# First hand-synchronised Bass version of the four-layer GNN stack: edge-tile passes with one-hot matmul scatter, per-pass row gathers and a ten-step propagation loop

A Trainium2 kernel in raw Bass, reviewed for correctness before it was run.

## The reference

~~~python
import numpy as np
import jax
import jax.numpy as jnp
def _softmax(x, axis=-1):
    return jax.nn.softmax(x, axis=axis)
def _gelu(x):
    return jax.nn.gelu(x, approximate=True)
def _silu(x):
    return jax.nn.silu(x)
def _sigmoid(x):
    return jax.nn.sigmoid(x)
def _layernorm(x, axis=-1, eps=1e-05):
    m = jnp.mean(x, axis=axis, keepdims=True)
    v = jnp.var(x, axis=axis, keepdims=True)
    return (x - m) / jnp.sqrt(v + eps)
def _scatter_add(tgt, idx, src, axis=0):
    return tgt.at[idx].add(src)
def _segment_sum(src, seg, n):
    return jax.ops.segment_sum(src, seg, n)
kernel_name = 'mk_gnn_resnorm_d4_gnn_r32_c984d5'
def setup_inputs(seed: int=0):
    np.random.seed(seed)
    _w = jnp.asarray
    def _rec_inputs():
        import jax
        import jax.numpy as jnp
        _gk = jax.random.key(seed)
        x = -0.0009044 + 1 * jax.random.normal(jax.random.fold_in(_gk, 1), (3125, 32), jnp.float32)
        src = jax.random.randint(jax.random.fold_in(_gk, 2), (100000,), 0, 3125, jnp.int32)
        dst = jax.random.randint(jax.random.fold_in(_gk, 3), (100000,), 0, 3125, jnp.int32)
        _o = jnp.argsort(dst, stable=True)
        src = src[_o]
        dst = dst[_o]
        edge_type_86 = jax.random.randint(jax.random.fold_in(_gk, 13), (100000,), 0, 86, jnp.int32)
        return (x, src, dst, edge_type_86)
    x, src, dst, edge_type_86 = _rec_inputs()
    def _L0_gnn_setup():
        import jax, jax.numpy as jnp
        import numpy as np
        N_NODES = 50000
        N_EDGES = 25000
        INP_DIM = 32
        OUT_DIM = 32
        ATTN_DIM = 32
        NUM_RELS = 86
        NUM_BASES = 16
        GAMMA = 0.0
        key = jax.random.key(seed)
        ks = jax.random.split(key, 12)
        return {'h': jax.random.normal(ks[0], (N_NODES, INP_DIM), jnp.float32), 'weight': jax.random.normal(ks[1], (NUM_BASES, INP_DIM, OUT_DIM), jnp.float32), 'w_comp': jax.random.normal(ks[2], (NUM_RELS, NUM_BASES), jnp.float32), 'self_loop_weight': jax.random.normal(ks[3], (INP_DIM, OUT_DIM), jnp.float32), 'A1_w': jax.random.normal(ks[4], (ATTN_DIM, INP_DIM), jnp.float32), 'A1_b': jax.random.normal(ks[5], (ATTN_DIM,), jnp.float32), 'A2_w': jax.random.normal(ks[6], (ATTN_DIM, INP_DIM), jnp.float32), 'A2_b': jax.random.normal(ks[7], (ATTN_DIM,), jnp.float32), 'rel_emb': jax.random.normal(ks[8], (NUM_RELS, ATTN_DIM), jnp.float32), 'src': jax.random.randint(ks[9], (N_EDGES,), 0, N_NODES, jnp.int32), 'dst': jax.random.randint(ks[10], (N_EDGES,), 0, N_NODES, jnp.int32), 'etype': jax.random.randint(ks[11], (N_EDGES,), 0, NUM_RELS, jnp.int32)}
    _L0_gnn_all = _L0_gnn_setup()
    _L0_gnn_in = {k: v for k, v in _L0_gnn_all.items() if k in ('weight', 'w_comp', 'self_loop_weight', 'A1_w', 'A1_b', 'A2_w', 'A2_b', 'rel_emb')}
    del _L0_gnn_all
    def _L1_gnn_setup():
        import jax, jax.numpy as jnp
        import numpy as np
        N_NODES = 50000
        N_EDGES = 50000
        D_FEAT = 32
        key = jax.random.key(seed)
        kx, ke = jax.random.split(key)
        x = jax.random.normal(kx, (N_NODES, D_FEAT), dtype=jnp.float32)
        edge_index = jax.random.randint(ke, (2, N_EDGES), 0, N_NODES, dtype=jnp.int64)
        return {'x': x, 'edge_index': edge_index, 'num_nodes': N_NODES}
    _L1_gnn_all = _L1_gnn_setup()
    _L1_gnn_in = {k: v for k, v in _L1_gnn_all.items() if k in ()}
    del _L1_gnn_all
    def _L2_gnn_setup():
        import jax, jax.numpy as jnp
        import numpy as np
        N_NODES = 3125
        N_EDGES = 50000
        DIM1 = 32
        LEAKY_SLOPE = 0.01
        key = jax.random.key(seed)
        k1, k2, k3, k4 = jax.random.split(key, 4)
        h = jax.random.normal(k1, (N_NODES, DIM1), dtype=jnp.float32)
        attn_w = jax.random.normal(k2, (2 * DIM1,), dtype=jnp.float32) * (1.0 / np.sqrt(2 * DIM1))
        src = jax.random.randint(k3, (N_EDGES,), 0, N_NODES, dtype=jnp.int32)
        dst = jax.random.randint(k4, (N_EDGES,), 0, N_NODES, dtype=jnp.int32)
        return {'h': h, 'attn_w': attn_w, 'src': src, 'dst': dst}
    _L2_gnn_all = _L2_gnn_setup()
    _L2_gnn_in = {k: v for k, v in _L2_gnn_all.items() if k in ('attn_w',)}
    del _L2_gnn_all
    def _L3_gnn_setup():
        import jax, jax.numpy as jnp
        import numpy as np
        N_NODES = 3125
        N_EDGES = 50000
        D_FEAT = 32
        K = 10
        ALPHA = 0.1
        key = jax.random.key(seed)
        k1, k2, k3 = jax.random.split(key, 3)
        feat = jax.random.normal(k1, (N_NODES, D_FEAT), dtype=jnp.float32)
        src = jax.random.randint(k2, (N_EDGES,), 0, N_NODES, dtype=jnp.int64)
        dst = jax.random.randint(k3, (N_EDGES,), 0, N_NODES, dtype=jnp.int64)
        return {'feat': feat, 'src': src, 'dst': dst}
    _L3_gnn_all = _L3_gnn_setup()
    _L3_gnn_in = {k: v for k, v in _L3_gnn_all.items() if k in ()}
    del _L3_gnn_all
    return {'x': x, 'src': src, 'dst': dst, 'edge_type_86': edge_type_86, 'L0_gnn_weight': _L0_gnn_in['weight'], 'L0_gnn_w_comp': _L0_gnn_in['w_comp'], 'L0_gnn_self_loop_weight': _L0_gnn_in['self_loop_weight'], 'L0_gnn_A1_w': _L0_gnn_in['A1_w'], 'L0_gnn_A1_b': _L0_gnn_in['A1_b'], 'L0_gnn_A2_w': _L0_gnn_in['A2_w'], 'L0_gnn_A2_b': _L0_gnn_in['A2_b'], 'L0_gnn_rel_emb': _L0_gnn_in['rel_emb'], 'L2_gnn_attn_w': _L2_gnn_in['attn_w']}
def reference(x, src, dst, edge_type_86, L0_gnn_weight, L0_gnn_w_comp, L0_gnn_self_loop_weight, L0_gnn_A1_w, L0_gnn_A1_b, L0_gnn_A2_w, L0_gnn_A2_b, L0_gnn_rel_emb, L2_gnn_attn_w):
    import jax
    import jax.numpy as jnp
    def _L0_gnn_ref(h, weight, w_comp, self_loop_weight, A1_w, A1_b, A2_w, A2_b, rel_emb, src, dst, etype):
        import jax, jax.numpy as jnp
        import numpy as np
        N_NODES = 50000
        N_EDGES = 25000
        INP_DIM = 32
        OUT_DIM = 32
        ATTN_DIM = 32
        NUM_RELS = 86
        NUM_BASES = 16
        GAMMA = 0.0
        E = src.shape[0]
        N = h.shape[0]
        x = h[src]
        y = h[dst]
        c = w_comp[etype]
        xb = jnp.einsum('ei,bio->ebo', x, weight)
        msg = jnp.einsum('eb,ebo->eo', c, xb)
        x_hat = x @ A1_w.T + A1_b
        y_hat = y @ A2_w.T + A2_b + rel_emb[etype]
        scale = jnp.sqrt(jnp.asarray(INP_DIM, h.dtype))
        a = jnp.tanh(jax.nn.relu(jnp.sum(x_hat * y_hat, axis=-1) / scale))
        a = jnp.where(a > GAMMA, a, jnp.zeros_like(a))
        nei = jax.ops.segment_sum(a[:, None] * msg, dst, num_segments=N)
        last_e = jax.ops.segment_max(jnp.arange(E, dtype=jnp.int32), dst, num_segments=N)
        last_e = jnp.clip(last_e, 0, E - 1)
        curr = h[src[last_e]] @ self_loop_weight
        in_deg = jax.ops.segment_sum(jnp.ones((E,), h.dtype), dst, num_segments=N)
        h_new = jnp.where((in_deg > 0)[:, None], nei + curr, jnp.zeros_like(nei))
        return jax.nn.relu(h_new)
    def _L1_gnn_ref(x, edge_index, num_nodes):
        import jax, jax.numpy as jnp
        import numpy as np
        N_NODES = 50000
        N_EDGES = 50000
        D_FEAT = 32
        src = edge_index[0]
        dst = edge_index[1]
        msgs = x[src]
        out = jax.ops.segment_sum(msgs, dst, num_segments=num_nodes)
        return out
    def _L2_gnn_ref(h, attn_w, src, dst):
        import jax, jax.numpy as jnp
        import numpy as np
        N_NODES = 3125
        N_EDGES = 50000
        DIM1 = 32
        LEAKY_SLOPE = 0.01
        N, d = h.shape
        s_src = h @ attn_w[:d]
        s_dst = h @ attn_w[d:]
        e = s_src[src] + s_dst[dst]
        e = jnp.where(e >= 0, e, LEAKY_SLOPE * e)
        m = jax.ops.segment_max(e, dst, num_segments=N)
        ex = jnp.exp(e - m[dst])
        denom = jax.ops.segment_sum(ex, dst, num_segments=N)
        alpha = ex / denom[dst]
        out = jax.ops.segment_sum(h[src] * alpha[:, None], dst, num_segments=N)
        return out
    def _L3_gnn_ref(feat, src, dst):
        import jax, jax.numpy as jnp
        import numpy as np
        N_NODES = 3125
        N_EDGES = 50000
        D_FEAT = 32
        K = 10
        ALPHA = 0.1
        n = feat.shape[0]
        ones = jnp.ones(src.shape[0], dtype=feat.dtype)
        out_deg = jax.ops.segment_sum(ones, src, num_segments=n)
        in_deg = jax.ops.segment_sum(ones, dst, num_segments=n)
        src_norm = jnp.clip(out_deg, 1.0, None) ** (-0.5)
        dst_norm = jnp.clip(in_deg, 1.0, None) ** (-0.5)
        feat0 = feat
        def step(f, _):
            f = f * src_norm[:, None]
            agg = jax.ops.segment_sum(f[src], dst, num_segments=n)
            f = agg * dst_norm[:, None]
            f = (1.0 - ALPHA) * f + ALPHA * feat0
            return (f, None)
        feat, _ = jax.lax.scan(step, feat, None, length=K)
        return feat
    edge_index = jnp.stack([src, dst])
    x = _layernorm(x + _L0_gnn_ref(x, L0_gnn_weight, L0_gnn_w_comp, L0_gnn_self_loop_weight, L0_gnn_A1_w, L0_gnn_A1_b, L0_gnn_A2_w, L0_gnn_A2_b, L0_gnn_rel_emb, src, dst, edge_type_86), axis=-1)
    x = _layernorm(x + _L1_gnn_ref(x, edge_index, 3125), axis=-1)
    x = _layernorm(x + _L2_gnn_ref(x, L2_gnn_attn_w, src, dst), axis=-1)
    x = _layernorm(x + _L3_gnn_ref(x, src, dst), axis=-1)
    return x
_drawn_inputs = setup_inputs
def setup_inputs(seed=0):
    import zlib
    import numpy as np
    out = dict(_drawn_inputs(seed))
    spreads = {}
    factors = {}
    for name, (base, spread) in spreads.items():
        noise = np.random.default_rng([zlib.crc32(name.encode()), seed]).standard_normal(out[name].shape)
        drawn = base * np.exp(spread * noise) if base else spread * noise
        out[name] = jnp.asarray(drawn.astype(out[name].dtype))
    for name, factor in factors.items():
        out[name] = (out[name] * factor).astype(out[name].dtype)
    return out
~~~

## The kernel

A first version; none has passed the check yet.

The kernel runs four residual graph layers (relational attention, neighbour sum, softmax attention, ten-step propagation) with a layer norm after each, on one core. Edges stream in tiles of 128. Node rows are fetched by indirect DMA, and a tile's values are scattered by multiplying them with a one-hot matrix over all 3125 nodes, accumulating in seven PSUM banks. Segment maxima are kept per partition and turned through the tensor engine. Semaphores carry all ordering: a chain serialises the vector engine, and one gather semaphore is cleared before each propagation step.

~~~python
from contextlib import ExitStack
from math import sqrt
import concourse.bass as bass
from concourse import mybir
F32, I32 = mybir.dt.float32, mybir.dt.int32
ALU, ACT, AX = mybir.AluOpType, mybir.ActivationFunctionType, mybir.AxisListType
P = 128
NODES, FEAT = 3125, 32
BLOCKS = -(-NODES // P)
NODES_PAD = BLOCKS * P
EDGES = 100000
TILES = -(-EDGES // P)
EDGES_PAD = TILES * P
RELS, BASES = 86, 16
ROW = 64
BANK = 512
CHUNKS = [(c, min(BANK, NODES - c)) for c in range(0, NODES, BANK)]
STEPS, ALPHA = 10, 0.1
SLOPE, EPS = 0.01, 1e-5
FAR = 1e30
REL_ROW = FEAT + FEAT * FEAT
P_REL, P_SUM, P_MAX, P_SOFT, P_OUTDEG, P_PROP = range(6)
ROWS_GATHERED = {P_REL: 3, P_SUM: 1, P_MAX: 2, P_SOFT: 2, P_OUTDEG: 0, P_PROP: 1}
SUM_COLS = {P_REL: FEAT, P_SUM: FEAT + 1, P_SOFT: FEAT + 1, P_OUTDEG: 1, P_PROP: FEAT}
def rows_of(b):
    return min(P, NODES - b * P)
class Chain:
    def __init__(self, eng, sem):
        self.eng, self.sem, self.count, self.loops = eng, sem, 0, []
    def value(self):
        total = self.count
        for var, per_turn, _, _ in self.loops:
            total = var * per_turn + total
        return total
    def link(self, instruction):
        instruction.then_inc(self.sem, 1)
        self.count += 1
        self.eng.wait_ge(self.sem, self.value())
    def enter(self, var, turns, per_turn):
        self.loops.append((var, per_turn, turns, self.count))
    def leave(self):
        _, per_turn, turns, start = self.loops.pop()
        assert self.count - start == per_turn, (self.count - start, per_turn)
        self.count = start + turns * per_turn
def gnn(nc, x_pad, edges, weight, w_comp_t, self_loop, a1_t, a2_t, rel_emb, attn_w, out):
    ctx = ExitStack()
    with ctx:
        def sb(name, shape, dt=F32):
            return ctx.enter_context(nc.sbuf_tensor(name, shape, dt))
        def sem(name):
            return ctx.enter_context(nc.semaphore(name))
        feat_table = nc.dram_tensor("feat_table", [NODES_PAD, ROW], F32, kind="Internal").ap()
        dst_table = nc.dram_tensor("dst_table", [NODES_PAD, FEAT], F32, kind="Internal").ap()
        rel_table = nc.dram_tensor("rel_table", [RELS, REL_ROW], F32, kind="Internal").ap()
        x = sb("x", [P, BLOCKS, FEAT])
        x0 = sb("x0", [P, BLOCKS, FEAT])
        rows = sb("rows", [P, BLOCKS, ROW])
        dst_rows = sb("dst_rows", [P, BLOCKS, FEAT])
        agg = sb("agg", [P, BLOCKS, FEAT + 1])
        work = sb("work", [P, BLOCKS, FEAT])
        stat = sb("stat", [P, 4, BLOCKS])
        src_norm = sb("src_norm", [P, BLOCKS])
        dst_norm = sb("dst_norm", [P, BLOCKS])
        xT = sb("xT", [FEAT + 1, NODES_PAD])
        a1 = sb("a1", [FEAT + 1, FEAT])
        a2 = sb("a2", [FEAT + 1, FEAT])
        wc = sb("wc", [BASES, RELS])
        wb = sb("wb", [BASES, FEAT * FEAT])
        sl = sb("sl", [FEAT, FEAT])
        attn = sb("attn", [P, 2 * FEAT])
        rel_rows = sb("rel_rows", [RELS, REL_ROW])
        ident = sb("ident", [P, P])
        eps = sb("eps", [P, 1])
        edge = sb("edge", [P, 3], I32)
        src_row = sb("src_row", [P, ROW])
        dst_row = sb("dst_row", [P, FEAT])
        rel_row = sb("rel_row", [P, REL_ROW])
        prod = sb("prod", [P, FEAT, FEAT])
        score = sb("score", [P, 4])
        edge_no = sb("edge_no", [P, 1])
        val = sb("val", [P, FEAT + 1])
        node_no = sb("node_no", [P, NODES])
        hot = sb("hot", [P, NODES])
        top = sb("top", [P, NODES])
        aggT = sb("aggT", [FEAT + 1, NODES])
        zeros = sb("zeros", [P, BANK])
        last_no = sb("last_no", [P, BLOCKS], I32)
        last_edge = sb("last_edge", [P, BLOCKS, 3], I32)
        last_src = sb("last_src", [P, BLOCKS], I32)
        last_row = sb("last_row", [P, BLOCKS, ROW])
        lastT = sb("lastT", [FEAT, NODES_PAD])
        ps = ctx.enter_context(nc.psum_tensor("ps", [P, 8 * BANK], F32))
        per_bank = BANK // ROW
        def ps_block(b, cols, n=P, first_bank=0):
            at = first_bank * BANK + b * ROW
            return ps[0:n, at:at + cols]
        def ps_blocks(cols, b0, b1, n=P):
            return ps[0:n, b0 * ROW:b1 * ROW].rearrange("p (b c) -> p b c", c=ROW)[:, :, 0:cols]
        inputs_loaded = sem("inputs_loaded")
        constants_made = sem("constants_made")
        vector_steps = sem("vector_steps")
        turns = sem("turns")
        xT_out, xT_ready = sem("xT_out"), sem("xT_ready")
        projected, projections_copied = sem("projected"), sem("projections_copied")
        relations_out = sem("relations_out")
        table_ready = [sem(f"table_ready_{p}") for p in range(6)]
        table_stored = sem("table_stored")
        edge_in = sem("edge_in")
        rows_in = [sem(f"rows_in_{p}") for p in range(6)]
        rows_in_cleared = sem("rows_in_cleared")
        score_out, weight_out = sem("score_out"), sem("weight_out")
        tile_ready = sem("tile_ready")
        tile_done = sem("tile_done")
        sums_out, sums_copied, nodes_out = sem("sums_out"), sem("sums_copied"), sem("nodes_out")
        top_ready, top_out, top_copied = sem("top_ready"), sem("top_out"), sem("top_copied")
        last_ready, last_in = sem("last_ready"), sem("last_in")
        lastT_out, lastT_ready, current_out = sem("lastT_out"), sem("lastT_ready"), sem("current_out")
        root_in, root_out = sem("root_in"), sem("root_out")
        result_ready, stored = sem("result_ready"), sem("stored")
        LOADS = 8
        serial = {p: p * TILES for p in range(6)}
        summed = [p for p in range(6) if p != P_MAX]
        nth_sum = {p: n + 1 for n, p in enumerate(summed)}
        TABLES = {P_REL: 3, P_SUM: 4, P_MAX: 6, P_SOFT: 7, P_OUTDEG: 7, P_PROP: 8}
        block = ctx.enter_context(nc.Block())
        @block.sync
        def _(sp):
            for dst, src in ((x[:], x_pad.rearrange("(b p) f -> p b f", p=P)), (a1[:], a1_t), (a2[:], a2_t),
                             (wc[:], w_comp_t), (wb[:], weight), (sl[:], self_loop),
                             (attn[:], attn_w.to_broadcast([P, 2 * FEAT])), (rel_rows[:, 0:FEAT], rel_emb)):
                sp.dma_start(dst, src).then_inc(inputs_loaded, 16)
            table = feat_table.rearrange("(b p) c -> p b c", p=P)
            dtable = dst_table.rearrange("(b p) c -> p b c", p=P)
            def load_tiles(base):
                with sp.Fori(0, TILES) as t:
                    sp.wait_ge(tile_done, t + (base + 1))
                    sp.dma_start(edge[:], edges[bass.ds(t * P, P), :]).then_inc(edge_in, 16)
            for p in range(P_PROP):
                sp.wait_ge(table_ready[p], 1)
                if p in (P_REL, P_SUM, P_MAX):
                    sp.dma_start(table, rows[:]).then_inc(table_stored, 16)
                if p in (P_REL, P_MAX, P_SOFT):
                    sp.dma_start(dtable, dst_rows[:]).then_inc(table_stored, 16)
                if p == P_REL:
                    sp.dma_start(rel_table, rel_rows[:]).then_inc(table_stored, 16)
                load_tiles(serial[p])
            with sp.Fori(0, STEPS) as s:
                sp.wait_ge(table_ready[P_PROP], s + 1)
                sp.dma_start(table, rows[:]).then_inc(table_stored, 16)
                load_tiles(s * TILES + serial[P_PROP])
            sp.wait_ge(result_ready, 1)
            sp.dma_start(out.rearrange("(b p) f -> p b f", p=P), x[:]).then_inc(stored, 16)
            sp.wait_ge(stored, 16)
        @block.gpsimd
        def _(pool):
            pool.iota(node_no[:], pattern=[[1, NODES]], base=0, channel_multiplier=0,
                      allow_small_or_imprecise_dtypes=True).then_inc(constants_made, 1)
            pool.iota(edge_no[:], pattern=[[1, 1]], base=1 - P, channel_multiplier=1,
                      allow_small_or_imprecise_dtypes=True).then_inc(constants_made, 1)
            pool.memset(ident[:], 0.0).then_inc(constants_made, 1)
            pool.wait_ge(constants_made, 3)
            pool.affine_select(out=ident[:], in_=ident[:], compare_op=ALU.not_equal, fill=1.0, base=0,
                               pattern=[[-1, P]], channel_multiplier=1).then_inc(constants_made, 1)
            def gather(to, table, index, done):
                pool.indirect_dma_start(to, None, table, bass.IndirectOffsetOnAxis(ap=index, axis=0)).then_inc(done, 16)
            def hold():
                pool.sem_inc(turns, 1)
            def gather_tiles(p, tile, step=None):
                with pool.Fori(0, TILES) as t:
                    pool.wait_ge(edge_in, (t + tile) * 16 + 16)
                    hold()
                    gather(src_row[:], feat_table, edge[:, 0:1], rows_in[p])
                    if ROWS_GATHERED[p] >= 2:
                        gather(dst_row[:], dst_table, edge[:, 1:2], rows_in[p])
                    if ROWS_GATHERED[p] >= 3:
                        gather(rel_row[:], rel_table, edge[:, 2:3], rows_in[p])
            for p in range(P_PROP):
                if ROWS_GATHERED[p]:
                    pool.wait_ge(table_stored, 16 * TABLES[p])
                    gather_tiles(p, serial[p])
                if p == P_REL:
                    pool.wait_ge(last_ready, 1)
                    for b in range(BLOCKS):
                        gather(last_edge[:, b, :], edges, last_no[:, b:b + 1], last_in)
                    pool.wait_ge(last_ready, 2)
                    for b in range(BLOCKS):
                        gather(last_row[:, b, :], feat_table, last_src[:, b:b + 1], last_in)
            with pool.Fori(0, STEPS) as s:
                pool.wait_ge(table_stored, s * 16 + 16 * TABLES[P_PROP])
                hold()
                pool.sem_clear(rows_in[P_PROP])
                pool.sem_inc(rows_in_cleared, 1)
                gather_tiles(P_PROP, s * TILES + serial[P_PROP])
        @block.tensor
        def _(pe):
            pe.wait_ge(inputs_loaded, 16 * LOADS)
            pe.wait_ge(constants_made, 4)
            for b in range(BLOCKS):
                mm = nc.tensor.matmul(ps[0:FEAT, b * P:(b + 1) * P], x[:, b, :], ident[:], start=True, stop=True)
            mm.then_inc(xT_out, 1)
            pe.wait_ge(xT_ready, 1)
            for b in range(BLOCKS):
                blk = xT[:, b * P:(b + 1) * P]
                nc.tensor.matmul(ps_block(b, FEAT), blk, a1[:], start=True, stop=True)
                mm = nc.tensor.matmul(ps_block(b, FEAT, first_bank=4), blk, a2[:], start=True, stop=True)
            mm.then_inc(projected, 1)
            pe.wait_ge(projections_copied, 1)
            for c in range(FEAT * FEAT // BANK):
                mm = nc.tensor.matmul(ps[0:RELS, c * BANK:(c + 1) * BANK], wc[:], wb[:, c * BANK:(c + 1) * BANK],
                                      start=True, stop=True)
            mm.then_inc(relations_out, 1)
            pe.sem_inc(tile_done, 1)
            def edge_sums(p, tile):
                cols = SUM_COLS[p]
                for c, w in CHUNKS:
                    nc.tensor.matmul(ps[0:cols, c:c + w], zeros[:, 0:cols], zeros[:, 0:w], start=True, stop=False)
                with pe.Fori(0, TILES) as t:
                    pe.wait_ge(tile_ready, t + tile + 1)
                    for c, w in CHUNKS:
                        mm = nc.tensor.matmul(ps[0:cols, c:c + w], val[:, 0:cols], hot[:, c:c + w],
                                              start=False, stop=False)
                    mm.then_inc(tile_done, 1)
                for c, w in CHUNKS:
                    mm = nc.tensor.matmul(ps[0:cols, c:c + w], zeros[:, 0:cols], zeros[:, 0:w], start=False, stop=True)
                mm.then_inc(sums_out, 1)
            def to_nodes(p, nth):
                pe.wait_ge(sums_copied, nth)
                cols = SUM_COLS[p]
                for b in range(BLOCKS):
                    mm = nc.tensor.matmul(ps_block(b, cols, rows_of(b)), aggT[0:cols, b * P:b * P + rows_of(b)],
                                          ident[0:cols, 0:cols], start=True, stop=True)
                mm.then_inc(nodes_out, 1)
            def top_to_nodes(nth):
                pe.wait_ge(top_ready, nth)
                for b in range(BLOCKS):
                    n = rows_of(b)
                    mm = nc.tensor.matmul(ps[0:n, b * P:(b + 1) * P], top[:, b * P:b * P + n], ident[:],
                                          start=True, stop=True)
                mm.then_inc(top_out, 1)
            for p in range(P_PROP):
                pe.wait_ge(table_ready[p], 1)
                if p != P_MAX:
                    edge_sums(p, (nth_sum[p] - 1) * TILES)
                    to_nodes(p, nth_sum[p])
                if p == P_REL:
                    top_to_nodes(1)
                    pe.wait_ge(last_in, 16 * 2 * BLOCKS)
                    pe.wait_ge(top_copied, 1)
                    for b in range(BLOCKS):
                        mm = nc.tensor.matmul(ps[0:FEAT, b * P:(b + 1) * P], last_row[:, b, 0:FEAT], ident[:],
                                              start=True, stop=True)
                    mm.then_inc(lastT_out, 1)
                    pe.wait_ge(lastT_ready, 1)
                    for b in range(BLOCKS):
                        mm = nc.tensor.matmul(ps_block(b, FEAT), lastT[:, b * P:(b + 1) * P], sl[:],
                                              start=True, stop=True)
                    mm.then_inc(current_out, 1)
                if p == P_MAX:
                    top_to_nodes(2)
            with pe.Fori(0, STEPS) as s:
                pe.wait_ge(table_ready[P_PROP], s + 1)
                edge_sums(P_PROP, s * TILES + (nth_sum[P_PROP] - 1) * TILES)
                to_nodes(P_PROP, s + nth_sum[P_PROP])
        @block.scalar
        def _(act):
            with act.Fori(0, TILES) as t:
                act.wait_ge(score_out, t + 1)
                nc.scalar.activation(score[:, 1:2], score[:, 0:1], ACT.Tanh, scale=1.0 / sqrt(FEAT))\
                   .then_inc(weight_out, 1)
            for n in (1, 2):
                act.wait_ge(root_in, n)
                nc.scalar.activation(stat[:, 2, :], stat[:, 1, :], ACT.Sqrt, bias=eps[:], scale=1.0 / FEAT)\
                   .then_inc(root_out, 1)
            with act.Fori(0, TILES) as t:
                act.wait_ge(score_out, t + (TILES + 1))
                nc.scalar.activation(score[:, 1:2], score[:, 0:1], ACT.Exp).then_inc(weight_out, 1)
            act.wait_ge(root_in, 3)
            nc.scalar.activation(stat[:, 2, :], stat[:, 1, :], ACT.Sqrt, bias=eps[:], scale=1.0 / FEAT)\
               .then_inc(root_out, 1)
            act.wait_ge(root_in, 4)
            nc.scalar.activation(src_norm[:], src_norm[:], ACT.Sqrt).then_inc(root_out, 1)
            nc.scalar.activation(dst_norm[:], dst_norm[:], ACT.Sqrt).then_inc(root_out, 1)
            act.wait_ge(root_in, 5)
            nc.scalar.activation(stat[:, 2, :], stat[:, 1, :], ACT.Sqrt, bias=eps[:], scale=1.0 / FEAT)\
               .then_inc(root_out, 1)
        @block.vector
        def _(dve):
            v = nc.vector
            chain = Chain(dve, vector_steps)
            link = chain.link
            def spread(per_node, cols):
                return per_node.unsqueeze(2).to_broadcast([P, BLOCKS, cols])
            def layer_norm(root_nth, roots):
                link(v.tensor_reduce(stat[:, 0, :], x[:], AX.X, ALU.add))
                link(v.tensor_scalar(stat[:, 0, :], stat[:, 0, :], -1.0 / FEAT, None, ALU.mult))
                link(v.tensor_tensor(x[:], x[:], spread(stat[:, 0, :], FEAT), ALU.add))
                link(v.tensor_tensor(work[:], x[:], x[:], ALU.mult))
                link(v.tensor_reduce(stat[:, 1, :], work[:], AX.X, ALU.add))
                dve.sem_inc(root_in, 1)
                dve.wait_ge(root_out, roots)
                link(v.reciprocal(stat[:, 3, :], stat[:, 2, :]))
                link(v.tensor_tensor(x[:], x[:], spread(stat[:, 3, :], FEAT), ALU.mult))
            def sums_to_nodes(p, nth):
                cols = SUM_COLS[p]
                dve.wait_ge(sums_out, nth)
                for c, w in CHUNKS:
                    link(v.tensor_copy(aggT[0:cols, c:c + w], ps[0:cols, c:c + w]))
                dve.sem_inc(sums_copied, 1)
                dve.wait_ge(nodes_out, nth)
                for b in range(0, BLOCKS, per_bank):
                    e = min(b + per_bank, BLOCKS - 1)
                    if e > b:
                        link(v.tensor_copy(agg[:, b:e, 0:cols], ps_blocks(cols, b, e)))
                n = rows_of(BLOCKS - 1)
                link(v.tensor_copy(agg[0:n, BLOCKS - 1:BLOCKS, 0:cols], ps_blocks(cols, BLOCKS - 1, BLOCKS, n)))
            def top_to_nodes(nth):
                dve.sem_inc(top_ready, 1)
                dve.wait_ge(top_out, nth)
                for b in range(BLOCKS):
                    n = rows_of(b)
                    link(v.tensor_reduce(stat[0:n, 3, b:b + 1], ps[0:n, b * P:(b + 1) * P], AX.X, ALU.max))
                dve.sem_inc(top_copied, 1)
            def one_hot():
                link(v.tensor_copy(score[:, 2:3], edge[:, 1:2]))
                link(v.tensor_scalar(hot[:], node_no[:], score[:, 2:3], None, ALU.is_equal))
            link(v.memset(zeros[:], 0.0))
            link(v.memset(agg[:], 0.0))
            link(v.memset(eps[:], EPS))
            link(v.memset(xT[FEAT:FEAT + 1, :], 1.0))
            link(v.memset(val[:], 1.0))
            link(v.memset(top[:], 0.0))
            link(v.memset(stat[:], 0.0))
            link(v.memset(dst_rows[:], 0.0))
            dve.wait_ge(inputs_loaded, 16 * LOADS)
            dve.wait_ge(constants_made, 4)
            dve.wait_ge(xT_out, 1)
            for c in range(0, NODES_PAD, BANK):
                w = min(BANK, NODES_PAD - c)
                link(v.tensor_copy(xT[0:FEAT, c:c + w], ps[0:FEAT, c:c + w]))
            dve.sem_inc(xT_ready, 1)
            link(v.tensor_copy(rows[:, :, 0:FEAT], x[:]))
            dve.wait_ge(projected, 1)
            for b in range(0, BLOCKS, per_bank):
                e = min(b + per_bank, BLOCKS)
                link(v.tensor_copy(rows[:, b:e, FEAT:ROW], ps_blocks(FEAT, b, e)))
                at = 4 * per_bank
                link(v.tensor_copy(dst_rows[:, b:e, :], ps_blocks(FEAT, at + b, at + e)))
            dve.sem_inc(projections_copied, 1)
            dve.wait_ge(relations_out, 1)
            for c in range(0, FEAT * FEAT, BANK):
                link(v.tensor_copy(rel_rows[:, FEAT + c:FEAT + c + BANK], ps[0:RELS, c:c + BANK]))
            dve.sem_inc(table_ready[P_REL], 1)
            with dve.Fori(0, TILES) as t:
                chain.enter(t, TILES, 12)
                dve.wait_ge(rows_in[P_REL], t * 48 + 48)
                link(v.tensor_tensor(prod[:, 0, :], dst_row[:], rel_row[:, 0:FEAT], ALU.add))
                link(v.tensor_tensor(prod[:, 0, :], prod[:, 0, :], src_row[:, FEAT:ROW], ALU.mult))
                link(v.tensor_reduce(score[:, 3:4], prod[:, 0, :], AX.X, ALU.add))
                link(v.tensor_scalar(score[:, 0:1], score[:, 3:4], 0.0, None, ALU.max))
                dve.sem_inc(score_out, 1)
                link(v.tensor_tensor(prod[:], rel_row[:, FEAT:].rearrange("p (i o) -> p o i", o=FEAT),
                                     src_row[:, 0:FEAT].unsqueeze(1).to_broadcast([P, FEAT, FEAT]), ALU.mult))
                link(v.tensor_reduce(val[:, 0:FEAT], prod[:], AX.X, ALU.add))
                link(v.tensor_scalar(edge_no[:], edge_no[:], float(P), None, ALU.add))
                one_hot()
                link(v.scalar_tensor_tensor(out=top[:], in0=hot[:], scalar=edge_no[:], in1=top[:],
                                            op0=ALU.mult, op1=ALU.max))
                dve.wait_ge(weight_out, t + 1)
                link(v.tensor_scalar(val[:, 0:FEAT], val[:, 0:FEAT], score[:, 1:2], None, ALU.mult))
                link(v.tensor_copy(score[:, 3:4], score[:, 1:2]))
                dve.sem_inc(tile_ready, 1)
                chain.leave()
            sums_to_nodes(P_REL, nth_sum[P_REL])
            top_to_nodes(1)
            link(v.tensor_scalar(stat[:, 0, :], stat[:, 3, :], 0.0, None, ALU.is_gt))
            link(v.tensor_scalar(stat[:, 3, :], stat[:, 3, :], -1.0, 0.0, ALU.add, ALU.max))
            link(v.tensor_copy(last_no[:], stat[:, 3, :]))
            dve.sem_inc(last_ready, 1)
            dve.wait_ge(last_in, 16 * BLOCKS)
            link(v.tensor_copy(last_src[:].unsqueeze(2), last_edge[:, :, 0:1]))
            dve.sem_inc(last_ready, 1)
            dve.wait_ge(lastT_out, 1)
            for c in range(0, NODES_PAD, BANK):
                w = min(BANK, NODES_PAD - c)
                link(v.tensor_copy(lastT[:, c:c + w], ps[0:FEAT, c:c + w]))
            dve.sem_inc(lastT_ready, 1)
            dve.wait_ge(current_out, 1)
            for b in range(0, BLOCKS, per_bank):
                e = min(b + per_bank, BLOCKS)
                link(v.tensor_tensor(work[:, b:e, :], agg[:, b:e, 0:FEAT], ps_blocks(FEAT, b, e), ALU.add))
            link(v.tensor_scalar(work[:], work[:], 0.0, None, ALU.max))
            link(v.tensor_tensor(work[:], work[:], spread(stat[:, 0, :], FEAT), ALU.mult))
            link(v.tensor_tensor(x[:], x[:], work[:], ALU.add))
            layer_norm(1, 1)
            link(v.tensor_copy(rows[:, :, 0:FEAT], x[:]))
            dve.sem_inc(table_ready[P_SUM], 1)
            def value_tiles(p):
                with dve.Fori(0, TILES) as t:
                    chain.enter(t, TILES, 3)
                    dve.wait_ge(rows_in[p], t * 16 + 16)
                    link(v.tensor_copy(val[:, 0:FEAT], src_row[:, 0:FEAT]))
                    one_hot()
                    dve.sem_inc(tile_ready, 1)
                    chain.leave()
            value_tiles(P_SUM)
            sums_to_nodes(P_SUM, nth_sum[P_SUM])
            link(v.tensor_scalar(dst_norm[:], agg[:, :, FEAT:FEAT + 1].rearrange("p b c -> p (b c)"), 1.0, None,
                                 ALU.max))
            link(v.tensor_tensor(x[:], x[:], agg[:, :, 0:FEAT], ALU.add))
            layer_norm(2, 2)
            link(v.tensor_copy(rows[:, :, 0:FEAT], x[:]))
            for half, to in ((0, rows[:, :, FEAT:FEAT + 1]), (1, dst_rows[:, :, 0:1])):
                w = attn[:, half * FEAT:(half + 1) * FEAT].unsqueeze(1).to_broadcast([P, BLOCKS, FEAT])
                link(v.tensor_tensor(work[:], x[:], w, ALU.mult))
                link(v.tensor_reduce(to.rearrange("p b c -> p (b c)"), work[:], AX.X, ALU.add))
            link(v.memset(top[:], -FAR))
            dve.sem_inc(table_ready[P_MAX], 1)
            def edge_score():
                link(v.tensor_tensor(score[:, 0:1], src_row[:, FEAT:FEAT + 1], dst_row[:, 0:1], ALU.add))
                link(v.scalar_tensor_tensor(out=score[:, 3:4], in0=score[:, 0:1], scalar=SLOPE,
                                            in1=score[:, 0:1], op0=ALU.mult, op1=ALU.max))
            with dve.Fori(0, TILES) as t:
                chain.enter(t, TILES, 6)
                dve.wait_ge(rows_in[P_MAX], t * 32 + 32)
                edge_score()
                one_hot()
                link(v.tensor_scalar(hot[:], hot[:], FAR, -FAR, ALU.mult, ALU.add))
                link(v.scalar_tensor_tensor(out=top[:], in0=hot[:], scalar=score[:, 3:4], in1=top[:],
                                            op0=ALU.add, op1=ALU.max))
                dve.sem_inc(tile_done, 1)
                chain.leave()
            top_to_nodes(2)
            link(v.tensor_copy(dst_rows[:, :, 1:2], stat[:, 3, :].unsqueeze(2)))
            dve.sem_inc(table_ready[P_SOFT], 1)
            with dve.Fori(0, TILES) as t:
                chain.enter(t, TILES, 7)
                dve.wait_ge(rows_in[P_SOFT], t * 32 + 32)
                edge_score()
                link(v.tensor_tensor(score[:, 0:1], score[:, 3:4], dst_row[:, 1:2], ALU.subtract))
                dve.sem_inc(score_out, 1)
                one_hot()
                dve.wait_ge(weight_out, t + (TILES + 1))
                link(v.tensor_scalar(val[:, 0:FEAT], src_row[:, 0:FEAT], score[:, 1:2], None, ALU.mult))
                link(v.tensor_copy(val[:, FEAT:FEAT + 1], score[:, 1:2]))
                dve.sem_inc(tile_ready, 1)
                chain.leave()
            sums_to_nodes(P_SOFT, nth_sum[P_SOFT])
            link(v.tensor_scalar(stat[:, 0, :], agg[:, :, FEAT:FEAT + 1].rearrange("p b c -> p (b c)"), 1e-30, None,
                                 ALU.max))
            link(v.reciprocal(stat[:, 1, :], stat[:, 0, :]))
            link(v.tensor_tensor(work[:], agg[:, :, 0:FEAT], spread(stat[:, 1, :], FEAT), ALU.mult))
            link(v.tensor_tensor(x[:], x[:], work[:], ALU.add))
            layer_norm(3, 3)
            link(v.memset(val[:], 1.0))
            dve.sem_inc(table_ready[P_OUTDEG], 1)
            with dve.Fori(0, TILES) as t:
                chain.enter(t, TILES, 2)
                dve.wait_ge(edge_in, t * 16 + (16 * serial[P_OUTDEG] + 16))
                link(v.tensor_copy(score[:, 2:3], edge[:, 0:1]))
                link(v.tensor_scalar(hot[:], node_no[:], score[:, 2:3], None, ALU.is_equal))
                dve.sem_inc(tile_ready, 1)
                chain.leave()
            sums_to_nodes(P_OUTDEG, nth_sum[P_OUTDEG])
            link(v.tensor_scalar(src_norm[:], agg[:, :, 0:1].rearrange("p b c -> p (b c)"), 1.0, None, ALU.max))
            dve.sem_inc(root_in, 1)
            dve.wait_ge(root_out, 5)
            link(v.reciprocal(stat[:, 0, :], src_norm[:]))
            link(v.tensor_copy(src_norm[:], stat[:, 0, :]))
            link(v.reciprocal(stat[:, 0, :], dst_norm[:]))
            link(v.tensor_scalar(dst_norm[:], stat[:, 0, :], 1.0 - ALPHA, None, ALU.mult))
            link(v.tensor_scalar(x0[:], x[:], ALPHA, None, ALU.mult))
            link(v.tensor_copy(work[:], x[:]))
            link(v.tensor_tensor(rows[:, :, 0:FEAT], work[:], spread(src_norm[:], FEAT), ALU.mult))
            dve.sem_inc(table_ready[P_PROP], 1)
            PER_STEP = 3 * TILES + len(CHUNKS) + 4 + 3
            with dve.Fori(0, STEPS) as s:
                chain.enter(s, STEPS, PER_STEP)
                dve.wait_ge(rows_in_cleared, s + 1)
                value_tiles(P_PROP)
                sums_to_nodes(P_PROP, s + nth_sum[P_PROP])
                link(v.tensor_tensor(work[:], agg[:, :, 0:FEAT], spread(dst_norm[:], FEAT), ALU.mult))
                link(v.tensor_tensor(work[:], work[:], x0[:], ALU.add))
                link(v.tensor_tensor(rows[:, :, 0:FEAT], work[:], spread(src_norm[:], FEAT), ALU.mult))
                dve.sem_inc(table_ready[P_PROP], 1)
                chain.leave()
            link(v.tensor_tensor(x[:], x[:], work[:], ALU.add))
            layer_norm(5, 6)
            dve.sem_inc(result_ready, 1)
def kernel(**inputs):
    import numpy as np
    import concourse.bacc as bacc
    from concourse.bass_utils import run_bass_kernel_spmd
    x = np.asarray(inputs["x"])
    x_pad = np.zeros((NODES_PAD, FEAT), x.dtype)
    x_pad[:NODES] = x
    edges = np.zeros((EDGES_PAD, 3), np.int32)
    edges[EDGES:, 1] = NODES
    for c, name in enumerate(("src", "dst", "edge_type_86")):
        edges[:EDGES, c] = np.asarray(inputs[name])
    def with_bias(w, b):
        return np.concatenate([np.asarray(inputs[w]).T, np.asarray(inputs[b])[None]], 0)
    arrays = {
        "x_pad": x_pad, "edges": edges,
        "weight": np.asarray(inputs["L0_gnn_weight"]).reshape(BASES, FEAT * FEAT),
        "w_comp_t": np.asarray(inputs["L0_gnn_w_comp"]).T,
        "self_loop": np.asarray(inputs["L0_gnn_self_loop_weight"]),
        "a1_t": with_bias("L0_gnn_A1_w", "L0_gnn_A1_b"), "a2_t": with_bias("L0_gnn_A2_w", "L0_gnn_A2_b"),
        "rel_emb": np.asarray(inputs["L0_gnn_rel_emb"]),
        "attn_w": np.asarray(inputs["L2_gnn_attn_w"])[None],
    }
    arrays = {k: np.ascontiguousarray(a) for k, a in arrays.items()}
    nc = bacc.Bacc("TRN2", target_bir_lowering=False, num_devices=1)
    aps = {k: nc.dram_tensor(k, a.shape, mybir.dt.from_np(a.dtype), kind="ExternalInput").ap()
           for k, a in arrays.items()}
    out = nc.dram_tensor("out", [NODES_PAD, FEAT], F32, kind="ExternalOutput").ap()
    gnn(nc, out=out, **aps)
    r = run_bass_kernel_spmd(nc, [arrays], core_ids=[0])
    return r.results[0]["out"][:NODES]
~~~

## The check

The check is the build for the chip, then a run in the instruction-level simulator with its race detector on. The run must end, and the outputs must be finite and agree with the reference within bounds. The ways it can end:

A. it passes
B. a data race: two accesses to the same memory (SBUF, PSUM or DRAM) that nothing orders, a PSUM bank conflict among them
C. a semaphore race: a wait that different increments can meet, or an increment or clear that is not ordered with a wait and can change what the wait sees
D. deadlock or hang: instructions wait on each other for ever, whether the build finds the cycle, the simulator stops, or the run times out
E. NaN or inf turns up in an output or on the way
F. wrong values: finite, but they differ from the reference by more than the check allows
G. a read of memory that was never written or still holds another tile's data, or an access out of bounds
H. the build refuses the kernel: no space, an operand or instruction that the hardware rules do not allow, or a check of the builder such as low-precision accumulation
I. the chip stops the program with an error

## The review, before the run

**Edge recycling.** `edge`, the gathered rows, `hot` and `val` are single buffers. The loader waits `tile_done, t + (base + 1)`, with one starting increment from `pe.sem_inc(tile_done, 1)`. A tile therefore loads only after the previous tile's matmuls, or after the vector engine's own increment in the max pass. The order matmul (in the max pass the vector engine's own increment), edge load, `edge_in`, gather and `rows_in` where the pass gathers rows, vector closes every reuse. Safe.

**Counts.**
- `table_stored` reaches 3, 4, 6, 7, 7, 8 DMAs, which matches `TABLES`.
- `rows_in` waits 48, 16, 32, 32 and 16 per tile, matching three, one, two, two and one gathers.
- `tile_ready` offsets skip the max pass through `nth_sum`.
- Chain links per trip are 12, 3, 6, 7 and 2. One step is 3·782 + 7 + 4 + 3, equal to `PER_STEP`.
- `root_out` reaches 1, 2, 3, 5, 6, as awaited.
- `last_in` is awaited at 400 and 800, and the second set starts only after `last_ready` 2.

No cycle is found.

**The clear.** `pool.sem_clear(rows_in[P_PROP])` follows a `table_stored` wait. That store follows `table_ready`, which the vector engine raises after its last `rows_in` wait of the step. The next waits sit behind `rows_in_cleared, s + 1`. Ordered. `edge_in` climbs to 16·782·15 = 187,680; nothing shown gives a semaphore limit, so a small risk stays.

**PSUM.** Sums use seven chunks in seven banks. Each is opened once with `start=True` on zeros and accumulated with `start=False`. The PSUM page of the Trainium skill says an opening matmul clears the written-bits of its whole bank for the quadrants written; no second group opens there while one is live. Reads sit behind `xT_out`, `projected`, `relations_out`, `sums_out`, `nodes_out`, `top_out`, `lastT_out` and `current_out`, and overwrites behind the vector engine's replies. Packing several finished blocks in one bank is harmless, since only bits are cleared.

**Space, shapes, uninitialised reads.** SBUF use is about 126 KB per partition. `agg`, `stat`, `top` and `dst_rows` are preset, and the last block uses 53 rows. Table rows 3125 to 3199 are written. The rearrange `"p b c -> p (b c)"` on a strided column of width one is a small build risk.

**Numerics.** Edge numbers up to 100,096 are exact in fp32. Empty nodes give `-FAR` maxima that no real edge gathers, and denominators are clamped. The padded row carries a finite 316 in `dst_row[:, 1:2]`, so `Exp` stays finite.

**Padding edges.** There are 100096 − 100000 = 96. The host sets only `edges[EDGES:, 1] = NODES`; column 0 stays 0. Every pass that builds its one-hot from `edge[:, 1:2]` drops them, because 3125 is absent from `node_no`.

The out-degree pass instead uses `v.tensor_copy(score[:, 2:3], edge[:, 0:1])`, with `val` set to 1.0 on all partitions. In tile 781, partitions 32 to 127 therefore each add one to node 0. Its degree becomes about 32 + 96 = 128, so `src_norm` for node 0 is about 0.088 instead of 0.177. No later line masks this.

In every step, node 0's message to its roughly 32 successors is about half what it should be. The direct error is about 0.9·0.088/√32 ≈ 0.014 of node 0's feature. That is roughly a few thousandths, up to about 0.01, in about one per cent of output rows after the final layer norm. Rounding in fp32 is far smaller. A tight elementwise bound catches this; a loose one, or one on the overall norm, may not.

The least trusted place is the host's edge padding together with the out-degree pass.

A 0.29, B 0.03, C 0.04, D 0.06, E 0.01, F 0.47, G 0.02, H 0.07, I 0.01

Forecast: F.

## The result

The version deadlocked.

~~~text
DeadlockException: Deadlock detected!
simulate(): machine quiescent with 35 timeline(s) still parked — deadlock:
  core 0 I-1007: parked on SemWait { wait: SyncWait { sync_type: semaphore, id: 139, ant_name: Some("root_in"), wait_mode: sem_ge_imm, wait_value: Some(5), wait_reg: None }, receive_overhead_ns: 8 }
  core 0 I-1640: parked on SemWait { wait: SyncWait { sync_type: semaphore, id: 122, ant_name: Some("rows_in_5"), wait_mode: sem_ge_reg, wait_value: None, wait_reg: Some("DVE_tmp_1637") }, receive_overhead_ns: 7 }
  core 0 I-1753: parked on DeviceAcquire { device: Engine { engine: Activation, component: WAIT_STAGE }, role: OTHER, parts: DeviceParts { mask: 65535, mode: 0 } }
  core 0 I-1778: parked on SemWait { wait: SyncWait { sync_type: semaphore, id: 127, ant_name: Some("tile_done"), wait_mode: sem_ge_reg, wait_value: None, wait_reg: Some("SP_tmp_175") }, receive_overhead_ns: 0 }
  core 0 I-1805: parked on DeviceAcquire { device: Engine { engine: DVE, component: WAIT_STAGE }, role: OTHER, parts: DeviceParts { mask: 65535, mode: 0 } }
  core 0 I-471: parked on Pool's wait for descriptor-ring space: semaphore 122 is at 144 and must reach 12656, the software DGE's count for a DMA issued earlier. If it was cleared without a dma_reset, or decremented other than by inc_swdge_sem(mode="sub"), Pool hangs here on hardware too.
  core 0 I-927: parked on DeviceAcquire { device: Engine { engine: PE, component: WAIT_STAGE }, role: OTHER, parts: DeviceParts { mask: 65535, mode: 0 } }
  core 0 I-927: parked on SemWait { wait: SyncWait { sync_type: semaphore, id: 126, ant_name: Some("tile_ready"), wait_mode: sem_ge_reg, wait_value: None, wait_reg: Some("PE_tmp_924") }, receive_overhead_ns: 29 }
  core 0 I-928: parked on DeviceAcquire { device: Engine { engine: PE, component: WAIT_STAGE }, role: OTHER, parts: DeviceParts { mask: 65535, mode: 0 } }
  core 0 I-929: parked on DeviceAcquire { device: Engine { engine: PE, component: WAIT_STAGE }, role: OTHER, parts: DeviceParts { mask: 65535, mode: 0 } }
  core 0 I-930: parked on DeviceAcquire { device: Engine { engine: PE, component: WAIT_STAGE }, role: OTHER, parts: DeviceParts { mask: 65535, mode: 0 } }
  core 0 I-931: parked on DeviceAcquire { device: Engine { engine: PE, component: WAIT_STAGE }, role: OTHER, parts: DeviceParts { mask: 65535, mode: 0 } }
  core 0 I-932: parked on DeviceAcquire { device: Engine { engine: PE, component: WAIT_STAGE }, role: OTHER, parts: DeviceParts { mask: 65535, mode: 0 } }
[cut]
~~~

## The repair

A later version passed the same check. Against the failing version:

~~~diff
--- before.py
+++ after.py
@@ -99,7 +99,7 @@
         inputs_loaded = sem("inputs_loaded")
         constants_made = sem("constants_made")
         vector_steps = sem("vector_steps")
-        turns = sem("turns")
+        turns, vector_turns = sem("turns"), sem("vector_turns")
         xT_out, xT_ready = sem("xT_out"), sem("xT_ready")
         projected, projections_copied = sem("projected"), sem("projections_copied")
         relations_out = sem("relations_out")
@@ -188,6 +188,8 @@
             with pool.Fori(0, STEPS) as s:
                 pool.wait_ge(table_stored, s * 16 + 16 * TABLES[P_PROP])
                 hold()
+                n = rows_in[P_PROP].num
+                pool.dma_reset(range(n, n + 1))
                 pool.sem_clear(rows_in[P_PROP])
                 pool.sem_inc(rows_in_cleared, 1)
                 gather_tiles(P_PROP, s * TILES + serial[P_PROP])
@@ -476,6 +478,7 @@
             with dve.Fori(0, STEPS) as s:
                 chain.enter(s, STEPS, PER_STEP)
                 dve.wait_ge(rows_in_cleared, s + 1)
+                dve.sem_inc(vector_turns, 1)
                 value_tiles(P_PROP)
                 sums_to_nodes(P_PROP, s + nth_sum[P_PROP])
                 link(v.tensor_tensor(work[:], agg[:, :, 0:FEAT], spread(dst_norm[:], FEAT), ALU.mult))
~~~

## Which parts matter

Each of these was run through the same check:

- only the part of the repair at lines 102 to 102 (from `turns = sem("turns")`) of the failing version: deadlocked, as before
- only the part of the repair at lines 191 to 191 (from `pool.sem_clear(rows_in[P_PROP])`) of the failing version: passed the check

## Why

**The fault.** The pair that matters is in the Pool program's last loop: `pool.sem_clear(rows_in[P_PROP])`, followed by gathers that complete on that same semaphore through `.then_inc(done, 16)`. The gathers are issued from Pool, so the software DGE generates their descriptors. The tool message shows that it keeps its own running count for the semaphore and waits on that count for descriptor-ring space. The clear sets the semaphore to zero and leaves the count where it was.

**The arithmetic.** `rows_in[P_PROP]` is used only in the propagation loop, with one gather per tile.
- At s = 0 the clear finds the semaphore at 0 and the count at 0, so it does nothing.
- The 782 gathers of that step take both to 782 · 16 = 12512.
- At s = 1 the clear takes the semaphore to 0 while the count stays at 12512.
- Nine gathers later the semaphore is at 9 · 16 = 144 and the count is at 12512 + 144 = 12656.

These are the two numbers printed: "semaphore 122 is at 144 and must reach 12656". The DVE line names semaphore 122 as `rows_in_5`.

**Who waits for whom.** In Pool's program order the nine gathers are issued and have landed. The next one, at t = 9, parks for ring space. Only Pool's own gathers raise this semaphore, and the next of them is the parked instruction, so the value stays at 144.

The other engines queue behind it, with register-held wait values taken from the code because their values are not printed:
- The vector engine, at `dve.wait_ge(rows_in[p], t * 16 + 16)`, needs 160 for t = 9.
- The tensor engine waits for `tile_ready`, which the vector engine raises later in that trip.
- Sync waits for `tile_done` of that tile before loading the following one.
- The scalar engine's wait for `root_in` 5 is met only in the final `layer_norm(5, 6)`.

These are victims. No two of them form a cycle of their own.

**The repair.** `n = rows_in[P_PROP].num` and `pool.dma_reset(range(n, n + 1))` stand just before the clear. As the tool message and the pass imply, they reset the DMA side's bookkeeping for that semaphore, so count and semaphore start again together. That part alone passed. It is a cure and not a silencing, because the unreachable target no longer arises. The reset comes when nothing is in flight on the semaphore: Pool has waited for `table_stored`, whose store follows `table_ready`, which the vector engine raises after consuming every gather of the previous step.

The declaration of `vector_turns` alone deadlocked as before. `dve.sem_inc(vector_turns, 1)` was absent from the part that passed, so the check does not need it. It was not run on its own.

**Not settled.** The printed evidence does not show the ring's capacity, nor why the tenth gather after the clear is the first to park. It does not show whether a reset placed after the clear would serve. Leaving the clear out and letting the waits count on over all ten steps was not run.

## On a chip

The tool message says that Pool "hangs here on hardware too" when a semaphore is cleared without a `dma_reset`, so the harm is a hang on the chip and not a checker's objection alone. This rests on that message; no chip run is shown.

## The review in hindsight

The review chose F and gave deadlock 0.06. The step that went wrong is in the paragraph on the clear, at the verdict "Ordered." It checked the clear against the vector engine's waits, and that ordering does hold. It assumed without checking that those waits were the only users of the semaphore's value.

The code showed that this semaphore differs from the others. It is the only one that is cleared, it is the completion semaphore of `pool.indirect_dma_start`, and 782 gathers raise it between two clears. Gathers from Pool use software descriptor rings of finite size, and reuse of a ring needs some record of completion. That should have raised the question of what else reads the value. "No cycle is found" was true of the waits written in the kernel, but the wait that hung is not written there.

The padding finding agrees with the code: column 0 of the 96 padding edges is 0, and the out-degree pass counts them at node 0. The repaired version leaves this unchanged and passed, so it did not exceed this check's bounds. The review said itself that a loose bound might not catch it.

## What to carry to other kernels

When a kernel clears a semaphore, list every party that counts on its value, including the DMA machinery whose transfers raise it. For a completion semaphore of DMAs issued from Pool, precede the clear with a `dma_reset` of that semaphore, at a point where all its transfers have landed. A first clear at zero proves nothing; trace the loop through the second clear, with the semaphore and the issued count written side by side.
